# A change to a kernel

A Trainium2 kernel in raw Bass. Each change is traced through the code before it is run; then its result is given, and at the end why.

## The inputs

From the reference program:

~~~python
kernel_name = 'mk_hybrid_d1_jaxref_r8_9cba43'
~~~

The reference program's inputs, by name, type and shape:

~~~text
L0_attn_a_x: float32 [32, 256, 128]
L0_attn_a_Wq: float32 [128, 128]
L0_attn_a_Wk: float32 [128, 128]
L0_attn_a_Wv: float32 [128, 128]
L0_attn_a_Walpha: float32 [128, 16]
L0_attn_a_Wbeta: float32 [128, 16]
L0_attn_a_A_log: float32 [16]
L0_attn_a_dt_bias: float32 [16]
L0_attn_a_Wgate: float32 [128, 128]
L0_attn_a_Wout: float32 [128, 128]
L0_attn_a_rms_w: float32 [8]
L0_attn_b_W_qkv: float32 [128, 384]
L0_attn_b_W_q_lsr: float32 [16, 8, 32]
L0_attn_b_W_k_lsr: float32 [16, 8, 32]
L0_attn_b_lsr_core: float32 [16, 32]
L0_attn_b_W_o: float32 [128, 128]
L0_ffn_Wg: float32 [128, 8]
L0_ffn_W1: float32 [8, 128, 512]
L0_ffn_b1: float32 [8, 512]
L0_ffn_W2: float32 [8, 512, 128]
L0_ffn_b2: float32 [8, 128]
~~~

## The kernel

This version passes the check below. Parts that the changes do not touch are left out, as marked.

~~~python
import math
from contextlib import ExitStack
import concourse.bass as bass
from concourse import mybir
F32 = mybir.dt.float32
F16 = mybir.dt.float16
BF16 = mybir.dt.bfloat16
ALU = mybir.AluOpType
ACT = mybir.ActivationFunctionType
AX_X = mybir.AxisListType.X
P = 128
E = 128
H = 16
D = E // H
B = 32
T = 256
HG = 4
HL = H // HG
TC = 16
NC = T // TC
Q = 4
W = TC * B
SD = HL * D * D
LN_EPS = 1e-5
# ... lines 25 to 44 stand in the diff
OQ = 4
class Semaphores:
    def __init__(self, nc):
        self.nc, self.stack, self.all = nc, ExitStack(), []
    def get(self, name):
        self.all.append(self.stack.enter_context(self.nc.semaphore(name)))
        return self.all[-1]
    def release(self):
        with self.nc.Block() as block:
            @block.gpsimd
            def _(pool):
                for s in self.all:
                    pool.sem_clear(s)
        self.stack.close()
def setup_masks(nc, ctx, ident, head_ones):
    masks = ctx.enter_context(nc.semaphore("masks"))
    with nc.Block() as block:
        @block.gpsimd
        def _(pool):
            pool.memset(ident[:, :], 0.0).then_inc(masks, 1)
            pool.memset(head_ones[:, :], 1.0).then_inc(masks, 1)
            pool.wait_ge(masks, 2)
            pool.affine_select(out=ident[:, :], in_=ident[:, :], compare_op=ALU.not_equal, fill=1.0, base=0,
                               pattern=[[-1, P]], channel_multiplier=1).then_inc(masks, 1)
            ho = head_ones[:, :].rearrange("p (h d) -> p h d", d=D)
            pool.affine_select(out=ho, in_=ho, compare_op=ALU.is_ge, fill=0.0, base=0,
                               pattern=[[-D, H], [0, D]], channel_multiplier=1).then_inc(masks, 1)
            pool.wait_ge(masks, 4)
            pool.affine_select(out=ho, in_=ho, compare_op=ALU.is_ge, fill=0.0, base=D - 1,
                               pattern=[[D, H], [0, D]], channel_multiplier=-1).then_inc(masks, 1)
def scan(nc, ctx, A, ident, head_ones, bank, folding, raw):
    with ExitStack() as tmp:
        def sb(name, shape, dt=F32):
            return tmp.enter_context(nc.sbuf_tensor(name, shape, dt))
        def sem(name):
            return ctx.enter_context(nc.semaphore(name))
        ps_t, ps_k, ps_q, ps_d, ps_a, ps_g, ps_n, ps_o = bank
        eps_ln = sb("eps_ln", [P, 1])
        eps_rms = sb("eps_rms", [P, 1])
        one = sb("one", [P, 1])
        floor, minus_floor = sb("floor", [P, 1]), sb("minus_floor", [P, 1])
        wout_rms = sb("wout_rms", [P, E])
        k_bias = sb("k_bias", [P, 1])
        q_bias = sb("q_bias", [P, 1])
        wk, wq, wv, wg, wab, wout = (sb(n, [P, E]) for n in ("wk", "wq", "wv", "wg", "wab", "wout"))
        rmsw = sb("rmsw", [P, 1])
        dt_row = sb("dt_row", [1, P])
        ones_row = sb("ones_row", [1, W])
        pick_k = sb("pick_k", [P, P])
        pick_q = sb("pick_q", [P, P])
        a_log = sb("a_log", [P, HL])
        neg_a = sb("neg_a", [P, HL])
        xin = [sb(f"xin{p}", [P, Q, E]) for p in range(2)]
        xres = [sb(f"xres{p}", [P, Q, E]) for p in range(2)]
        x1 = [sb(f"x1_{p}", [P, Q, E]) for p in range(2)]
        center = sb("center", [P, P])
        mean_ones = sb("mean_ones", [P, P])
        xT, xsq, xlog, xrinv, xn = (sb(n, [P, W]) for n in ("xT", "xsq", "xlog", "xrinv", "xn"))
        ksq, qsq, aS, qR = (sb(n, [P, W]) for n in ("ksq", "qsq", "aS", "qR"))
        sums, slog = (sb(n, [P, TC, 2 * HL]) for n in ("sums", "slog"))
        krinv, qrinv, bk, bkk = (sb(n, [P, TC, HL]) for n in ("krinv", "qrinv", "bk", "bkk"))
        vS = sb("vS", [P, W])
        kS, qS, gE = ([sb(f"{n}{p}", [P, W]) for p in range(2)] for n in ("kS", "qS", "gE"))
        gabs, gexp, gln, glog, gsig, gR = (sb(n, [P, W]) for n in ("gabs", "gexp", "gln", "glog", "gsig", "gR"))
        kabS = [sb(f"kabS{p}", [P, W]) for p in range(2)]
        (zabs, u, s1, s2, zp, dlog, eb, eb1, mbeta) = (
            sb(n, [P, TC, HL]) for n in ("zabs", "u", "s1", "s2", "zp", "dlog", "eb", "eb1", "mbeta"))
        def held(at):
            return ps_d[:, at:at + TC * HL].rearrange("p (t h) -> p t h", h=HL)
        delta = ps_d[:, 0:HL * D]
        outer = ps_d[:, HL * D:HL * D + SD]
        poly, dtt, urec = (held(HL * D + SD + n * TC * HL) for n in range(3))
        alpha, mab = ([sb(f"{n}{p}", [P, TC, HL]) for p in range(2)] for n in ("alpha", "mab"))
        states = sb("states", [P, TC, SD])
        prod = [sb(f"prod{p}", [P, TC, HL * D, D + 1]) for p in range(2)]
        decayed = sb("decayed", [P, SD])
        sq = sb("sq", [P, TC, SD])
        osq = sb("osq", [P, W])
        olog, orinv, ounit, oE, og = (sb(n, [P, W]) for n in ("olog", "orinv", "ounit", "oE", "og"))
        consts = sem("consts")
# ... lines 125 to 137 left out
        prep_dve, post_dve, prep_act, post_act, prep_pe, post_pe, prep_pool, post_pool = (
            sem(n) for n in ("prep_dve", "post_dve", "prep_act", "post_act", "prep_pe", "post_pe",
                             "prep_pool", "post_pool"))
# ... lines 141 to 145 left out
        def prep_at(names, c, name):
            return c * len(names) + names.index(name) + 1
# ... lines 148 to 150 left out
        def run_chunks(eng, chunk):
            for i in range(NC // 2):
                for p in range(2):
                    chunk(i, p)
        def ahead(i, p):
            if isinstance(i, int) and i == NC // 2 - 1 and p:
                return None
            return (i, 1) if p == 0 else (i + 1, 0)
# ... lines 159 to 163 left out
        x1c = A["x1"].rearrange("b (c q l) e -> c l b q e", q=Q, l=4)
        block = tmp.enter_context(nc.Block())
        @block.sync
        def _(sp):
            def load(i, p):
                c = 2 * i + p
                wait(sp, prep_pe, prep_at(PREP_PE, c - 2, "xT") if not (isinstance(c, int) and c < 2) else 0)
                for l in range(4):
                    sp.dma_start(xin[p][32 * l:32 * l + 32, :, :], xc[c, l]).then_inc(x_in[p], 16)
            def load_res(i, p):
                c = 2 * i + p
                wait(sp, post_pe, prep_at(POST_PE, c - 2, "out") if not (isinstance(c, int) and c < 2) else 0)
                for l in range(4):
                    sp.dma_start(xres[p][32 * l:32 * l + 32, :, :], xc[c, l]).then_inc(x_res[p], 16)
            def store(i, p):
                c = 2 * i + p
                sp.wait_ge(post_act, prep_at(POST_ACT, c, "x1"))
                for l in range(4):
                    sp.dma_start(x1c[c, l], x1[p][32 * l:32 * l + 32, :, :]).then_inc(x1_out[p], 16)
# ... lines 183 to 195 left out
            def chunk(i, p):
                if i + 1 < NC // 2:
                    load(i + 1, p)
                if not (isinstance(i, int) and i == NC // 2 - 1 and p == 1):
# ... lines 200 to 202 left out
                if isinstance(i, int) and i == NC // 2 - 1 and p == 0:
# ... lines 204 to 207 left out
            store(NC // 2 - 1, 1)
            for p in range(2):
                sp.wait_ge(x1_out[p], 64 * (NC // 2))
        @block.gpsimd
        def _(pool):
# ... lines 213 to 223 left out
            pool.memset(states[:, TC - 1, :], 0.0).then_inc(consts, 1)
# ... lines 225 to 227 left out
            def prep(name, i, p):
                c = 2 * i + p
                g = nc.gpsimd
                if name == "beta_k":
                    pool.wait_ge(prep_dve, prep_at(PREP, c, "minus_beta"))
                    pool.wait_ge(prep_act, prep_at(PREP_ACT, c, "q_rinv"))
                    ins = g.tensor_tensor(bk[:, :, :], mbeta[:, :, :], krinv[:, :, :], ALU.mult)
                elif name == "beta_kk":
                    pool.wait_ge(prep_pool, prep_at(PREP_POOL, c, "beta_k"))
                    ins = g.tensor_tensor(bkk[:, :, :], bk[:, :, :], krinv[:, :, :], ALU.mult)
                elif name == "q_scaled":
                    pool.wait_ge(prep_dve, prep_at(PREP, c, "q_scan"))
                    ins = g.tensor_tensor(qS[p][:, :].rearrange("p (th i) -> p th i", i=D),
                                          qR[:, :].rearrange("p (th i) -> p th i", i=D),
                                          qrinv[:, :, :].rearrange("p t h -> p (t h)").unsqueeze(2)
                                          .to_broadcast([P, TC * HL, D]), ALU.mult)
                elif name == "beta_v":
                    pool.wait_ge(prep_pool, prep_at(PREP_POOL, c, "beta_k"))
                    ins = g.tensor_tensor(prod[p][:, :, :, D].rearrange("p t (h i) -> p (t h) i", i=D),
                                          vS[:, :].rearrange("p (th i) -> p th i", i=D),
                                          bk[:, :, :].rearrange("p t h -> p (t h)").unsqueeze(2)
                                          .to_broadcast([P, TC * HL, D]), ALU.mult)
                elif name == "minus_alpha_beta":
                    pool.wait_ge(prep_act, prep_at(PREP_ACT, c, "alpha"))
                    pool.wait_ge(prep_pool, prep_at(PREP_POOL, c, "beta_kk"))
                    ins = g.tensor_tensor(mab[p][:, :, :], alpha[p][:, :, :], bkk[:, :, :], ALU.mult)
                else:
                    pool.wait_ge(prep_pool, prep_at(PREP_POOL, c, "minus_alpha_beta"))
                    ins = g.tensor_tensor(kabS[p][:, :].rearrange("p (th i) -> p th i", i=D),
                                          kS[p][:, :].rearrange("p (th i) -> p th i", i=D),
                                          mab[p][:, :, :].rearrange("p t h -> p (t h)").unsqueeze(2)
                                          .to_broadcast([P, TC * HL, D]), ALU.mult)
                ins.then_inc(prep_pool, 1)
            def gate(i, p):
                c = 2 * i + p
                pool.wait_ge(prep_act, prep_at(PREP_ACT, c, "gate_rows"))
                if c >= 2:
                    pool.wait_ge(post_pool, prep_at(POST_POOL, c - 2, "o_gated"))
                nc.gpsimd.tensor_tensor(gE[p][:, :], gR[:, :], gsig[:, :], ALU.mult).then_inc(gated, 1)
            def post(name, i, p):
                c = 2 * i + p
                if name == "o_unit":
                    pool.wait_ge(post_act, prep_at(POST_ACT, c, "o_rinv"))
                    ins = nc.gpsimd.tensor_tensor(ounit[:, :], oE[:, :], orinv[:, :], ALU.mult)
                else:
                    pool.wait_ge(post_pool, prep_at(POST_POOL, c, "o_unit"))
                    if not (isinstance(c, int) and c == 0):
                        pool.wait_ge(post_pe, prep_at(POST_PE, c - 1, "out"))
                    ins = nc.gpsimd.tensor_tensor(og[:, :], ounit[:, :], gE[p][:, :], ALU.mult)
                ins.then_inc(post_pool, 1)
            for name in PREP_POOL:
                prep(name, 0, 0)
            def chunk(i, p):
                c = 2 * i + p
                for t in range(TC):
                    pool.wait_ge(state_ready, c * TC + t + 1)
                    if t == 0:
                        pool.wait_ge(prep_pool, prep_at(PREP_POOL, c, "q_scaled"))
                    if t % (TC // OQ) == 0 and behind(i, p):
                        pool.wait_ge(o_sums, OQ * (c - 1) + t // (TC // OQ) + 1)
                    qb = qS[p][:, 32 * t:32 * t + 32].rearrange("p (h j) -> p h j", h=HL).unsqueeze(2)
                    nc.gpsimd.tensor_tensor(
                        sq[:, t, :].rearrange("p (h i j) -> p h i j", h=HL, i=D),
                        states[:, t, :].rearrange("p (h i j) -> p h i j", h=HL, i=D),
                        qb.to_broadcast([P, HL, D, D]), ALU.mult).then_inc(sq_ready, 1)
                    if t == GATE_STEP:
                        gate(i, p)
                    if behind(i, p):
                        for name in POST_POOL:
                            if POST_POOL_STEP[name] == t:
                                post(name, *behind(i, p))
                    if ahead(i, p):
                        for name in PREP_POOL:
                            if PREP_POOL_STEP[name] == t:
                                prep(name, *ahead(i, p))
            run_chunks(pool, chunk)
            for name in POST_POOL:
                post(name, NC // 2 - 1, 1)
        @block.tensor
        def _(pe):
            def turn(i, p):
                c = 2 * i + p
                pe.wait_ge(x_in[p], 64 * (i + 1))
                if c > 0:
                    pe.wait_ge(prep_dve, prep_at(PREP, c - 1, "ab_scan"))
# ... lines 313 to 326 stand in the diff
                c = 2 * i + p
                pe.wait_ge(prep_dve, prep_at(PREP, c, "xn"))
                if isinstance(c, int) and c == 0:
                    pe.wait_ge(weights, 16 * 7)
                    pe.wait_ge(wv_negated, 1)
                for w, ps in ((wv, ps_n), (wk, ps_k), (wq, ps_q)):
                    nc.tensor.matmul(ps[:, :], w[:, :], xn[:, :], start=True, stop=True).then_inc(prep_pe, 1)
            def gates(i, p):
                nc.tensor.matmul(ps_g[:, :], wg[:, :], xn[:, :], start=True, stop=True).then_inc(prep_pe, 1)
            def decays_and_norms(i, p):
                c = 2 * i + p
                if c == 0:
                    pe.wait_ge(picked, 2)
                nc.tensor.matmul(ps_t[:, :], wab[:, :], xn[:, :], start=True, stop=False)
                nc.tensor.matmul(ps_t[:, :], dt_row[:, :], ones_row[:, :], start=False, stop=False)
                pe.wait_ge(prep_act, prep_at(PREP_ACT, c, "k_sq"))
                nc.tensor.matmul(ps_t[:, :], pick_k[:, :], ksq[:, :], start=False, stop=False)
                pe.wait_ge(prep_act, prep_at(PREP_ACT, c, "q_sq"))
                nc.tensor.matmul(ps_t[:, :], pick_q[:, :], qsq[:, :], start=False, stop=True).then_inc(prep_pe, 1)
            def o_sum(i, p, n):
                c = 2 * i + p
                w = TC // OQ
                if n == 0 and behind(i, p):
                    pe.wait_ge(post_dve, c)
                pe.wait_ge(sq_ready, c * TC + (n + 1) * w)
                sv = sq[:, n * w:(n + 1) * w, :].rearrange("p t (hi j) -> p (t hi) j", j=D)
                for j in range(D):
                    ins = nc.tensor.matmul(ps_a[:, P * n:P * n + P], ident[:, :], sv[:, :, j],
                                           start=(j == 0), stop=(j == D - 1))
                ins.then_inc(o_sums, 1)
            def o_norm(i, p):
                c = 2 * i + p
                pe.wait_ge(post_act, prep_at(POST_ACT, c, "o_sq"))
                nc.tensor.matmul(ps_o[:, :], head_ones[:, :], osq[:, :], start=True, stop=True).then_inc(post_pe, 1)
            def out_proj(i, p):
                c = 2 * i + p
                pe.wait_ge(post_pool, prep_at(POST_POOL, c, "o_gated"))
                pe.wait_ge(post_act, prep_at(POST_ACT, c, "o_log"))
                pe.wait_ge(x_res[p], 64 * (i + 1))
                nc.tensor.matmul(ps_o[:, :], ident[:, :], xres[p][:, :, :].rearrange("p q e -> p (q e)"),
                                 start=True, stop=False)
                for q in range(Q):
                    ins = nc.tensor.matmul(ps_o[:, P * q:P * q + P], og[:, P * q:P * q + P], wout_rms[:, :],
# ... lines 370 to 384 stand in the diff
                    prep(*ahead(i, p))
                if behind(i, p):
                    bi, bp = behind(i, p)
                    if not (isinstance(i, int) and i == 0):
                        pe.wait_ge(post_act, prep_at(POST_ACT, 2 * bi + bp - 1, "x1"))
                    o_norm(bi, bp)
                if ahead(i, p):
                    decays_and_norms(*ahead(i, p))
                    gates(*ahead(i, p))
                o_sum(i, p, 0)
# ... lines 395 to 403 stand in the diff
            pe.wait_ge(post_act, prep_at(POST_ACT, NC - 2, "x1"))
            o_norm(NC // 2 - 1, 1)
            folding.scores(pe)
            folding.product(pe)
            out_proj(NC // 2 - 1, 1)
        @block.scalar
        def _(act):
            for g in range(HG):
                nc.scalar.dma_start(a_log[32 * g:32 * g + 32, :],
                                    A["A_log"][HL * g:HL * g + HL].partition_broadcast(32)).then_inc(per_head, 16)
            act.wait_ge(consts, 14)
            nc.scalar.preload_act_table_set("natural_log_exp_and_others")
            act.wait_ge(per_head, 16 * HG)
            nc.scalar.activation(neg_a[:, :], a_log[:, :], ACT.Exp).then_inc(neg_a_exp, 1)
            def prep(name, i, p):
                c = 2 * i + p
                def need(s, names, what):
                    act.wait_ge(s, prep_at(names, c, what))
                aview = aS[:, :].rearrange("p (t r) -> p t r", t=TC)
                if name == "xT":
                    need(prep_pe, PREP_PE, "xT")
                    ins = nc.scalar.activation(xT[:, :], ps_t[:, :], ACT.Copy)
                elif name == "x_sq":
                    need(prep_pe, PREP_PE, "xc")
                    ins = nc.scalar.activation(xsq[:, :], ps_k[:, :], ACT.Square)
                elif name == "x_log":
                    need(prep_pe, PREP_PE, "var")
                    ins = nc.scalar.activation(xlog[:, :], ps_q[:, :], ACT.Ln, bias=eps_ln[:, :])
                elif name == "x_rinv":
                    need(prep_act, PREP_ACT, "x_log")
                    ins = nc.scalar.activation(xrinv[:, :], xlog[:, :], ACT.Exp, scale=-0.5)
                elif name == "k_sq":
                    need(prep_pe, PREP_PE, "k")
                    ins = nc.scalar.activation(ksq[:, :], ps_k[:, :], ACT.Square)
                elif name == "q_sq":
                    need(prep_pe, PREP_PE, "q")
                    ins = nc.scalar.activation(qsq[:, :], ps_q[:, :], ACT.Square)
                elif name == "gate_abs":
                    need(prep_pe, PREP_PE, "g")
                    ins = nc.scalar.activation(gabs[:, :], ps_g[:, :], ACT.Abs)
                elif name == "gate_exp":
                    need(prep_act, PREP_ACT, "gate_abs")
                    ins = nc.scalar.activation(gexp[:, :], gabs[:, :], ACT.Exp, scale=-1.0)
                elif name == "gate_ln":
                    need(prep_act, PREP_ACT, "gate_exp")
                    ins = nc.scalar.activation(gln[:, :], gexp[:, :], ACT.Ln, bias=one[:, :])
                elif name == "gate_sig":
                    need(prep_dve, PREP, "gate_log")
                    if not (isinstance(c, int) and c == 0):
                        act.wait_ge(gated, c)
                    ins = nc.scalar.activation(gsig[:, :], glog[:, :], ACT.Exp)
                elif name == "gate_rows":
                    ins = nc.scalar.activation(gR[:, :], ps_g[:, :], ACT.Copy)
                elif name == "n_relu":
                    need(prep_dve, PREP, "ab_scan")
                    ins = nc.scalar.activation(sums[:, :, :], aview[:, :, 2 * HL:4 * HL], ACT.Relu, bias=minus_floor[:, :])
                elif name == "n_log":
                    need(prep_act, PREP_ACT, "n_relu")
                    ins = nc.scalar.activation(slog[:, :, :], sums[:, :, :], ACT.Ln, scale=float(2 ** LOG_SHIFT), bias=floor[:, :])
                elif name in ("k_rinv", "q_rinv"):
                    need(prep_act, PREP_ACT, "n_log")
                    at, dst, bias = (0, krinv, k_bias) if name[0] == "k" else (HL, qrinv, q_bias)
                    ins = nc.scalar.activation(dst[:, :, :], slog[:, :, at:at + HL], ACT.Exp, scale=-0.5, bias=bias[:, :])
                elif name == "z_abs":
                    need(prep_dve, PREP, "ab_scan")
                    ins = nc.scalar.activation(zabs[:, :, :], aview[:, :, 0:HL], ACT.Abs)
                elif name == "u":
                    need(prep_act, PREP_ACT, "z_abs")
                    ins = nc.scalar.activation(u[:, :, :], zabs[:, :, :], ACT.Exp, scale=-1.0)
                elif name == "beta_exp":
                    need(prep_dve, PREP, "ab_scan")
                    ins = nc.scalar.activation(eb[:, :, :], aview[:, :, HL:2 * HL], ACT.Exp, scale=-1.0)
                elif name == "alpha":
                    need(prep_dve, PREP, "decay_log")
                    ins = nc.scalar.activation(alpha[p][:, :, :], dlog[:, :, :], ACT.Exp)
                ins.then_inc(prep_act, 1)
            def post(name, i, p):
                c = 2 * i + p
                if name == "o_sq":
                    act.wait_ge(post_dve, prep_at(POST, c, "o_rows"))
                    ins = nc.scalar.activation(osq[:, :], oE[:, :], ACT.Square)
                elif name == "o_log":
                    act.wait_ge(post_pe, prep_at(POST_PE, c, "o_norm"))
                    ins = nc.scalar.activation(olog[:, :], ps_o[:, :], ACT.Ln, scale=1.0 / D, bias=eps_rms[:, :])
                elif name == "x1":
                    act.wait_ge(post_pe, prep_at(POST_PE, c, "out"))
                    if not (isinstance(c, int) and c < 2):
                        act.wait_ge(x1_out[p], 64 * i)
                    ins = nc.scalar.activation(x1[p][:, :, :].rearrange("p q e -> p (q e)"), ps_o[:, :], ACT.Copy)
                else:
                    act.wait_ge(post_act, prep_at(POST_ACT, c, "o_log"))
                    ins = nc.scalar.activation(orinv[:, :], olog[:, :], ACT.Exp, scale=-0.5)
# ... lines 496 to 501 stand in the diff
                    wait(act, state_ready, c * TC + t)
                    if t == 0:
                        act.wait_ge(prep_act, prep_at(PREP_ACT, c, "alpha"))
                    for h in range(HL):
                        ins = nc.scalar.activation(decayed[:, 64 * h:64 * h + 64],
                                                   states[:, (t - 1) % TC, 64 * h:64 * h + 64],
                                                   ACT.Copy, scale=alpha[p][:, t, h:h + 1])
                    ins.then_inc(decay_ready, 1)
                    if behind(i, p):
                        for name in POST_ACT:
                            if POST_ACT_STEP[name] == t:
# ... lines 513 to 520 stand in the diff
        @block.vector
        def _(dve):
            dve.wait_ge(consts, 14)
            for n, pick in enumerate((pick_k, pick_q)):
                at = 2 * HL + n * HL
                nc.vector.tensor_copy(pick[:, :].rearrange("p (g r) -> p g r", g=HG)[:, :, at:at + HL],
                                      head_ones[:, :].rearrange("p (g h d) -> p g h d", g=HG, h=HL)[:, :, :, 0]).then_inc(picked, 1)
            nc.vector.tensor_scalar(center[:, :], ident[:, :], -1.0 / E, None, ALU.add).then_inc(centered, 1)
            def prep(name, i, p):
                c = 2 * i + p
                def need(what):
                    dve.wait_ge(prep_dve, prep_at(PREP, c, what))
                def act_did(what):
                    dve.wait_ge(prep_act, prep_at(PREP_ACT, c, what))
                def pe_did(what):
                    dve.wait_ge(prep_pe, prep_at(PREP_PE, c, what))
                aview = aS[:, :].rearrange("p (t r) -> p t r", t=TC)
                def hl(x):
                    return x.unsqueeze(1).to_broadcast([P, TC, HL])
                v = nc.vector
                if name == "xn":
                    act_did("x_rinv")
                    ins = v.tensor_tensor(xn[:, :], ps_k[:, :], xrinv[:, :], ALU.mult)
                elif name == "v_scan":
                    pe_did("v")
                    ins = v.transpose(vS[:, :], ps_n[:, :])
                elif name == "ab_scan":
                    pe_did("ab")
                    ins = v.transpose(aS[:, :], ps_t[:, :])
                elif name == "k_scan":
                    act_did("k_sq")
# ... lines 552 to 557 stand in the diff
                    ins = v.scalar_tensor_tensor(glog[:, :], ps_g[:, :], 0.0, gln[:, :], ALU.min, ALU.subtract)
                elif name == "beta_den":
                    act_did("beta_exp")
                    ins = v.tensor_scalar(eb1[:, :, :], eb[:, :, :], -1.0, -1.0, ALU.mult, ALU.add)
                elif name == "minus_beta":
                    need("beta_den")
                    ins = v.reciprocal(mbeta[:, :, :], eb1[:, :, :])
                elif name == "z_pos":
                    need("ab_scan")
                    ins = v.tensor_scalar(zp[:, :, :], aview[:, :, 0:HL], 0.0, None, ALU.max)
                elif name == "u_plus_2":
                    act_did("u")
                    ins = v.tensor_scalar(poly[:, :, :], u[:, :, :], 2.0, None, ALU.add)
                elif name == "u_rec":
                    need("u_plus_2")
                    ins = v.reciprocal(urec[:, :, :], poly[:, :, :])
                elif name == "s":
                    need("u_rec")
                    ins = v.tensor_tensor(s1[:, :, :], u[:, :, :], urec[:, :, :], ALU.mult)
                elif name == "s2":
                    need("s")
                    ins = v.tensor_tensor(s2[:, :, :], s1[:, :, :], s1[:, :, :], ALU.mult)
                elif name == "h15":
                    need("s2")
                    ins = v.tensor_scalar(poly[:, :, :], s2[:, :, :], 1.0 / 15, None, ALU.mult)
                elif name[0] == "h" and name[1:].isdigit():
                    n = int(name[1:])
                    need(f"h{n + 2}")
                    ins = v.scalar_tensor_tensor(poly[:, :, :], poly[:, :, :], 1.0 / n, s2[:, :, :], ALU.add, ALU.mult)
                elif name == "log1p":
                    need("h3")
                    ins = v.scalar_tensor_tensor(poly[:, :, :], poly[:, :, :], 1.0, s1[:, :, :], ALU.add, ALU.mult)
                elif name == "dt":
                    need("log1p")
                    ins = v.scalar_tensor_tensor(dtt[:, :, :], poly[:, :, :], 2.0, zp[:, :, :], ALU.mult, ALU.add)
                elif name == "decay_log":
                    need("dt")
                    ins = v.tensor_tensor(dlog[:, :, :], dtt[:, :, :], hl(neg_a[:, :]), ALU.mult)
                ins.then_inc(prep_dve, 1)
            def post(name, i, p):
                c = 2 * i + p
                dve.wait_ge(o_sums, OQ * (c + 1))
                nc.vector.transpose(oE[:, :], ps_a[:, :]).then_inc(post_dve, 1)
            for name in PREP:
                if name == "v_scan":
                    dve.wait_ge(per_head, 16 * HG)
                    dve.wait_ge(neg_a_exp, 1)
                    nc.vector.tensor_scalar(neg_a[:, :], neg_a[:, :], -1.0, None, ALU.mult).then_inc(neg_a_ready, 1)
                    dve.wait_ge(neg_a_ready, 1)
                    dve.wait_ge(weights, 16 * 7)
                    nc.vector.tensor_scalar(wv[:, :], wv[:, :], -1.0, None, ALU.mult).then_inc(wv_negated, 1)
                prep(name, 0, 0)
            dve.wait_ge(out_weights, 16 * (1 + H))
            nc.vector.tensor_scalar(wout_rms[:, :], wout[:, :], rmsw[:, 0:1], None, ALU.mult).then_inc(wout_ready, 1)
            LINKS = 3
            def chunk(i, p):
                c = 2 * i + p
                def side(slot):
                    if behind(i, p):
                        for name in POST:
                            if POST_SLOT[name] == slot:
                                post(name, *behind(i, p))
                    if ahead(i, p):
                        for name in PREP:
                            if PREP_SLOT[name] == slot:
                                prep(name, *ahead(i, p))
                v = nc.vector
                for t in range(TC):
                    prev = states[:, (t - 1) % TC, :]
                    base = (c * TC + t) * LINKS
                    kt = kS[p][:, 32 * t:32 * t + 32].rearrange("p (h j) -> p h j", h=HL).unsqueeze(2) \
                        .to_broadcast([P, HL, D, D])
                    def hij(x):
                        return x.rearrange("p (h i j) -> p h i j", h=HL, i=D)
                    wait(dve, state_ready, c * TC + t)
                    if t == 0:
                        dve.wait_ge(prep_pool, prep_at(PREP_POOL, c, "k_scaled"))
                    v.tensor_tensor(prod[p][:, t, :, 0:D].rearrange("p (h i) j -> p h i j", h=HL), hij(prev),
                                    kabS[p][:, 32 * t:32 * t + 32].rearrange("p (h j) -> p h j", h=HL).unsqueeze(2)
                                    .to_broadcast([P, HL, D, D]), ALU.mult).then_inc(chain, 1)
# ... lines 638 to 647 left out
                    dve.wait_ge(decay_ready, c * TC + t + 1)
                    if behind(i, p) and t % (TC // OQ) == 0:
                        dve.wait_ge(sq_ready, (c - 1) * TC + t + TC // OQ)
# ... lines 651 to 654 left out
            for name in POST:
                post(name, NC // 2 - 1, 1)
# ... lines 657 to 686 left out
        self.before = sb("before", [P, P], F16)
# ... lines 688 to 781 left out
def ffn(nc, ctx, A, X, ident, bank, name, src=None, dst=None, early=None):
    with ExitStack() as tmp:
# ... lines 784 to 789 left out
        xn = [sb(f"xn{p}", [P, Q, E]) for p in range(2)]
# ... lines 791 to 794 left out
        xT = [sb(f"xT{p}", [P, W]) for p in range(2)]
# ... lines 796 to 941 left out
        def _(pe):
            def turn_tokens(i, p):
# ... lines 944 to 947 left out
                for q in range(Q):
                    ins = nc.tensor.transpose(bank[6 * p][:, P * q:P * q + P], xn[p][:, q, :], ident[:, :])
                ins.then_inc(xTp, 1)
            def logits_of(i, p):
# ... lines 952 to 955 left out
                for q in range(Q):
                    ins = nc.tensor.matmul(bank[1 + p][:, NX * q:NX * q + NX], xT[p][:, P * q:P * q + P], X.wgate[:, :],
# ... lines 958 to 983 left out
            def turn(i, p):
                j, b = AHEAD * i + p, p % 2
                pe.wait_ge(fetched[p], 32 * (turns(p) * calls + i + 1))
                if not early(j):
                    pe.wait_ge(x_low, j - 1)
                for r in range(BR):
                    ins = nc.tensor.transpose(ps_x[b][:, P * r:P * r + P], xs[p][:, r, :], ident[:, :])
                ins.then_inc(xT_ps, 1)
# ... lines 992 to 1016 left out
            turn(0, 0)
            turn(0, 1)
            def step(i, p, half):
# ... lines 1020 to 1022 left out
                if within(i, p, 2):
                    turn(*on_by(i, p, 2))
# ... lines 1025 to 1031 left out
        def _(act):
# ... lines 1033 to 1040 left out
            def copy(i, p):
# ... lines 1042 to 1045 left out
                nc.scalar.activation(xT[p][:, :], bank[6 * p][:, :], ACT.Copy).then_inc(xTr, 1)
                act.wait_ge(xnr, g + 1)
                nc.scalar.dma_start(normt[g], xn[p][:, :, :]).then_inc(xn_kept[p], 16)
# ... lines 1049 to 1116 left out
        def _(dve):
# ... lines 1118 to 1131 left out
            def normalise(i, p):
# ... lines 1133 to 1137 left out
                for q in range(Q):
                    ins = v.tensor_scalar(xn[p][:, q, :],
# ... lines 1140 to 1297 left out
TB = T // P
# ... lines 1299 to 1315 left out
class Folding:
# ... lines 1317 to 1326 left out
        self.core = sb("core", [P, DL])
# ... lines 1328 to 1339 left out
    def loads(self, sp):
        A = self.A
# ... lines 1342 to 1359 left out
    def turn(self, pe):
        t = self.nc.tensor
        pe.wait_ge(self.cored, 1)
        t.transpose(self.ps_lq[0:DL, 0:P], self.lq[:, :], self.ident[:, :])
        t.transpose(self.ps_lk[0:DL, 0:P], self.lk[:, :], self.ident[:, :])
        t.transpose(self.ps_wq[:, 0:P], self.wqkv[:, 0:P], self.ident[:, :]).then_inc(self.turned, 1)
# ... lines 1366 to 1419 left out
FRONT_DVE_AT = dict(add00=1, add01=1, add10=6, add11=6, stats0=8, stats1=8, aggr0=8, aggr1=8, xn0=12, xn1=12, x_low=15)
FRONT_ACT_AT = dict(rstd_log=9, rstd=9, x_high=14)
FRONT_PE_AT = 13
PROJ_PE_AT = dict(q01=1, q23=4, k01=6, k23=8, v=12)
PROJ_ACT_AT = dict(q01=1, q23=4, k01=6, k23=9, v=12)
PROJ_DVE_AT = dict(q01=2, q23=5, k01=7, k23=10, v=13)
MAXI_SECOND_AT = dict(larger1=0, high1=0, low1=0, rows1=3)
MAXI_FIRST_AT = dict(larger0=9, high0=9, low0=9, rows0=11)
TURN_SECOND_AT, TURN_FIRST_AT = 2, 10
TAIL_DVE_AT = dict(rec=4, yn=4, out=8)
# ... lines 1430 to 1440 left out
PS_X = dict(q01=0, q23=1, k01=1, k23=1, v=1)
FIRST_TWO = [(0, "q01"), (0, "q23"), (1, "q01"), (0, "k01"), (1, "q23"), (0, "k23"), (1, "k01"), (0, "v"), (1, "k23"), (1, "v")]
def attention(nc, ctx, A, X, experts, ident, bank):
    with ExitStack() as tmp:
# ... lines 1445 to 1457 left out
        xn = sb("xn", [P, TB, E])
# ... lines 1459 to 1595 left out
        def _(pe):
            mm = nc.tensor.matmul
            def front(i, p):
# ... lines 1599 to 1602 left out
                for k in range(TB):
                    ins = nc.tensor.transpose(xbank(b, 0)[:, P * k:P * k + P], (xn_next if b == 1 else xn)[:, k, :], ident[:, :])
# ... lines 1605 to 1822 left out
        def _(dve):
# ... lines 1824 to 1826 left out
            def front(name, i, p):
# ... lines 1828 to 1847 left out
                elif name.startswith("xn"):
                    if b < 3:
                        dve.wait_ge(front_act, at(FRONT_ACT, b, "rstd"))
                    else:
                        dve.wait_ge(front_dve, front_at(b, "scale"))
                        ins = v.scalar_tensor_tensor(xn[:, k, :], x_all[:, b * TB + k, :], mv[:, k, 0:1],
# ... lines 1854 to 1857 left out
                    ins = v.tensor_scalar((xn_next if b == 1 else xn)[:, k, :], x_all[:, b * TB + k, :], mv[:, k, 0:1], rstd[:, k:k + 1],
# ... lines 1859 to 1958 left out
            def step(i, p):
                for h in range(H):
# ... lines 1961 to 1980 left out
                    if later(i, p, 3):
                        for name in FRONT_DVE:
                            if FRONT_DVE_AT[name] == h and name[:2] != "xn":
# ... lines 1984 to 1988 left out
def build(nc, A):
    with ExitStack() as ctx:
# ... lines 1991 to 1999 left out
        with ExitStack() as early:
# ... lines 2001 to 2005 left out
            ffn(nc, ctx, A, experts, ident, bank, "ffn1", A["x1"], early=raw)
        attention(nc, ctx, A, heads, experts, ident, bank)
        ffn(nc, ctx, A, experts, ident, bank, "ffn2", dst=A["out"])
INPUTS = dict(x="L0_attn_a_x", Wq="L0_attn_a_Wq", Wk="L0_attn_a_Wk", Wv="L0_attn_a_Wv", Walpha="L0_attn_a_Walpha",
# ... lines 2010 to 2014 left out
def kernel(**inputs):
# ... lines 2016 to 2020 left out
    for name, long_name in INPUTS.items():
        a = np.ascontiguousarray(inputs[long_name])
        arrays[f"in_{name}"] = a
        A[name] = nc.dram_tensor(f"in_{name}", a.shape, mybir.dt.from_np(a.dtype), kind="ExternalInput").ap()
    A["x1"] = nc.dram_tensor("x1", (B, T, E), F32).ap()
    A["normed"] = nc.dram_tensor("normed", (B * T, E), F32).ap()
    A["slots"] = nc.dram_tensor("slots", (NJ * BS, E), F32).ap()
    A["out"] = nc.dram_tensor("out", (B, T, E), F32, kind="ExternalOutput").ap()
# ... lines 2029 to 2031 left out
~~~

## The check

Each version is built for the chip and then run in the instruction-level simulator with its race detector on. The run must end, and the outputs must be finite and agree with the reference within bounds. A version can fail by a data race, a semaphore race, a deadlock, NaN or inf, wrong values, a read of memory that it has not written, or a refusal by the build. The simulator fills memory that was never written with NaN and refuses most reads of bytes that still belong to an earlier tile.

## Change 1, to the kernel above

~~~diff
--- before.py
+++ after.py
@@ -25,20 +25,20 @@
 RMS_EPS = 1e-6
 LOG_SHIFT = 20
 PREP_SLOT = dict(
-    xn=16, v_scan=22, k_scan=24, q_scan=28, ab_scan=32, z_pos=33, u_plus_2=36, u_rec=37, beta_den=38, minus_beta=39,
-    s=40, s2=41, h15=42, h13=43, h11=44, h9=45, h7=46, h5=47, h3=48, log1p=49, dt=50, decay_log=51, gate_log=52)
+    xn=13, v_scan=18, k_scan=20, q_scan=24, ab_scan=28, z_pos=29, u_plus_2=32, u_rec=33, beta_den=34, minus_beta=35,
+    s=36, s2=37, h15=38, h13=39, h11=40, h9=41, h7=42, h5=43, h3=44, log1p=45, dt=46, decay_log=47, gate_log=52)
 PREP = sorted(PREP_SLOT, key=PREP_SLOT.get)
 POST = ["o_rows"]
-POST_SLOT = dict(o_rows=20)
-PREP_ACT_STEP = dict(xT=0, x_sq=1, x_log=2, x_rinv=3, k_sq=5, q_sq=6, z_abs=8, u=8, beta_exp=8, n_relu=9, n_log=9,
-                     k_rinv=9, q_rinv=9, gate_abs=10, gate_exp=11, gate_ln=12, alpha=13, gate_sig=14, gate_rows=15)
+POST_SLOT = dict(o_rows=17)
+PREP_ACT_STEP = dict(xT=-1, x_sq=0, x_log=2, x_rinv=2, k_sq=4, q_sq=5, z_abs=7, u=7, beta_exp=7, n_relu=8, n_log=8,
+                     k_rinv=8, q_rinv=8, gate_abs=10, gate_exp=11, gate_ln=12, alpha=12, gate_sig=14, gate_rows=15)
 PREP_ACT = list(PREP_ACT_STEP)
-POST_ACT_STEP = dict(o_sq=5, o_log=7, o_rinv=7, x1=14)
+POST_ACT_STEP = dict(o_sq=4, o_log=6, o_rinv=6, x1=14)
 POST_ACT = list(POST_ACT_STEP)
-PREP_POOL_STEP = dict(beta_k=10, beta_kk=10, beta_v=11, q_scaled=12, minus_alpha_beta=13, k_scaled=13)
+PREP_POOL_STEP = dict(beta_k=9, beta_kk=9, beta_v=12, minus_alpha_beta=13, k_scaled=13, q_scaled=14)
 GATE_STEP = 5
 PREP_POOL = list(PREP_POOL_STEP)
-POST_POOL_STEP = dict(o_unit=8, o_gated=9)
+POST_POOL_STEP = dict(o_unit=10, o_gated=11)
 POST_POOL = list(POST_POOL_STEP)
 PREP_PE = ["xT", "xc", "var", "v", "k", "q", "ab", "g"]
 POST_PE = ["o_norm", "out"]
@@ -313,14 +313,18 @@
                 for q in range(Q):
                     ins = nc.tensor.transpose(ps_t[:, P * q:P * q + P], xin[p][:, q, :], ident[:, :])
                 ins.then_inc(prep_pe, 1)
-            def center_and_square(i, p):
+            def center_rows(i, p):
                 c = 2 * i + p
                 if c == 0:
                     pe.wait_ge(centered, 1)
                 else:
-                    pe.wait_ge(prep_dve, prep_at(PREP, c - 1, "q_scan"))
+                    pe.wait_ge(prep_dve, prep_at(PREP, c - 1, "k_scan"))
                 pe.wait_ge(prep_act, prep_at(PREP_ACT, c, "xT"))
                 nc.tensor.matmul(ps_k[:, :], center[:, :], xT[:, :], start=True, stop=True).then_inc(prep_pe, 1)
+            def variance(i, p):
+                c = 2 * i + p
+                if c > 0:
+                    pe.wait_ge(prep_dve, prep_at(PREP, c - 1, "q_scan"))
                 pe.wait_ge(prep_act, prep_at(PREP_ACT, c, "x_sq"))
                 nc.tensor.matmul(ps_q[:, :], mean_ones[:, :], xsq[:, :], start=True, stop=True).then_inc(prep_pe, 1)
             def prep(i, p):
@@ -370,15 +374,17 @@
                                            start=False, stop=(q == Q - 1))
                 ins.then_inc(post_pe, 1)
             turn(0, 0)
-            center_and_square(0, 0)
+            center_rows(0, 0)
+            variance(0, 0)
             prep(0, 0)
             decays_and_norms(0, 0)
             gates(0, 0)
             turn(0, 1)
+            center_rows(0, 1)
             pe.wait_ge(wout_ready, 1)
             def chunk(i, p):
                 if ahead(i, p):
-                    center_and_square(*ahead(i, p))
+                    variance(*ahead(i, p))
                 if behind(i, p):
                     o_sum(*behind(i, p), OQ - 1)
                 if ahead(i, p):
@@ -395,9 +401,11 @@
                 o_sum(i, p, 1)
                 if behind(i, p):
                     out_proj(*behind(i, p))
+                if i + 1 < NC // 2:
+                    turn(i + 1, p)
                 o_sum(i, p, 2)
                 if i + 1 < NC // 2:
-                    turn(i + 1, p)
+                    center_rows(i + 1, p)
             run_chunks(pe, chunk)
             o_sum(NC // 2 - 1, 1, OQ - 1)
             folding.turn(pe)
@@ -496,6 +504,7 @@
                 ins.then_inc(post_act, 1)
             for name in PREP_ACT:
                 prep(name, 0, 0)
+            prep("xT", 0, 1)
             def chunk(i, p):
                 c = 2 * i + p
                 for t in range(TC):
@@ -513,8 +522,10 @@
                                 post(name, *behind(i, p))
                     if ahead(i, p):
                         for name in PREP_ACT:
-                            if PREP_ACT_STEP[name] == t:
+                            if name != "xT" and PREP_ACT_STEP[name] == t:
                                 prep(name, *ahead(i, p))
+                    if t == TC - 1 and i + 1 < NC // 2:
+                        prep("xT", i + 1, p)
             run_chunks(act, chunk)
             for name in POST_ACT:
                 post(name, NC // 2 - 1, 1)
@@ -552,6 +563,8 @@
                     ins = v.transpose(kS[p][:, :], ps_k[:, :])
                 elif name == "q_scan":
                     act_did("q_sq")
+                    if c > 0:
+                        dve.wait_ge(prep_pool, prep_at(PREP_POOL, c - 1, "q_scaled"))
                     ins = v.transpose(qR[:, :], ps_q[:, :])
                 elif name == "gate_log":
                     act_did("gate_ln")
~~~

### Trace

1. The diff, hunk by hunk.
 - Tables: `PREP_SLOT` values drop by 3 or 4 (`gate_log` stays). `o_rows` moves 20 to 17. ACT steps move earlier, `xT` becomes -1, `x_log` 2, `alpha` 12. In `PREP_POOL`, `q_scaled` moves from fourth to last. `o_unit`/`o_gated` go to 10/11.
 - PE: `center_and_square` splits into `center_rows` (xT, ps_k) and `variance` (xsq, ps_q), with waits on `k_scan` and `q_scan` of c-1.
 - PE prologue and chunk: `center_rows(0,1)` is added early; a chunk opens with `variance`.
 - PE chunk tail: `turn(i+1,p)` precedes `o_sum(2)`, and `center_rows(i+1,p)` follows it.
 - ACT: `prep("xT",0,1)` in the prologue, `prep("xT",i+1,p)` at t=15.
 - DVE: `q_scan` waits for `q_scaled` of c-1.

2. Every `prep_at` needs issue order equal to list order. DVE `PREP` is sorted by slot; the order of names is unchanged: xn, v_scan, k_scan, q_scan, ab_scan, ..., decay_log, gate_log. Slots up to 52 imply at least 53 slots over 16 steps; the calls to `side` are left out, but the old table already used every residue mod 4 within 36 to 52.

3. ACT order: the steps read -1, 0, 2, 2, 4, 5, 7, 7, 7, 8, 8, 8, 8, 10, 11, 12, 12, 14, 15, so they are monotone. Chunk 0 issues x_sq(1) to gate_rows(1), then at t=15, after that loop, xT(2). The prologue issued all of chunk 0 and xT(1). Chunk 13 (i=6, p=1) issues xT(15); chunks 14 and 15 issue none. Each of 16 chunks gets each name once, in order. The step of -1 never equals t, so with or without the `name != "xT"` test there are no duplicates.

4. PE order against `PREP_PE`: the prologue gives chunk 0's eight, then xT(1), xc(1). Chunk 0 gives var(1), v, k, q, ab, g of 1, then xT(2), xc(2). Chunk 13 ends with xc(15); chunk 14 does var(15) onward. The order matches.

5. Is ps_k safe under the earlier `center_rows(c+2)` in chunk c? It waits `prep_dve` for `k_scan(c+1)`, whose code has `act_did("k_sq")`. So both readers of k(c+1), the ACT Square and the DVE transpose, are finished, and xn(c+1) precedes. Then x_sq(c+2) waits xc, xn(c+2) waits x_rinv, and the k matmul waits `xn`. For c=1 the wait names k_scan(0). Closed.

6. Is ps_q safe? `variance(c)` waits `q_scan(c-1)`, and q_scan waited q_sq; x_log waits `var`; the q matmul waits xn, after x_rinv, after x_log. Closed.

7. ps_t: `turn(c+2)` waits `ab_scan(c+1)`, the last reader. It still follows ab(c+1) on PE, so `prep_pe` values hold. The next writer, `decays_and_norms(c+2)`, comes after `center_rows(c+2)` waited ACT's xT(c+2), so ps_t has been copied out. Closed.

8. The single buffers xT and xsq. xT(c+2) is written after `need(prep_pe, PREP_PE, "xT")`, a PE increment after xc(c+1), the last reader. The Trainium skill's TensorE page says matmuls complete in program order, so the count covers it. x_sq(c+1) waits xc(c+1), which follows var(c). xrinv is rewritten after var(c+1), which waited q_scan(c), after xn(c). xn(c+1) follows x_rinv(c+1), after var(c+1), after g(c). Closed.

9. `q_scaled` now comes after `k_scaled`, so DVE's t=0 wait on `k_scaled` no longer covers it. What was covered: qR, and qrinv. qR: `q_scan(c)` has the new wait on `q_scaled(c-1)`. qrinv: ACT's q_rinv(c+1) follows n_relu(c+1), which needs ab_scan(c+1), later in PREP than q_scan(c+1), which waited q_scaled(c). Both close.

10. The other buffers behind `k_scaled`: vS and prod column D belong to beta_v; mbeta, krinv, bk, bkk, alpha, mab[p] and kS[p] are read by names before or at k_scaled. All remain covered by the t=0 wait. The output of `q_scaled`, qS[p], is rewritten by q_scaled(c+1) at Pool step 14 of chunk c, last read by sq in chunk c-1. At t=12 Pool waited `o_sums` for 4(c-1)+4, which needs every sq of c-1. Pool's own readers wait at t=0 for `q_scaled` of c. Its reads have qrinv ready through beta_k's wait on q_rinv. Closed.

11. `o_unit` later, `o_rows` earlier: can oE be overwritten early? o_rows(c-1) in chunk c waits `o_sums` 4c, so all 16 sq of chunk c-1; o_gated(c-2) at step 11 of chunk c-1 waited o_unit(c-2) before sq t=12 was issued. Closed. orinv(c-1) follows o_norm(c-1), after out_proj(c-2), which waited o_gated(c-2). gE[p] is guarded by the o_gated(c-2) wait, done in chunk c-1 step 11 before `gate(c)` at step 5 of chunk c. Closed.

12. gR and ps_g: gate_sig(c+1) waits `gated` c+1, then gate_rows writes gR. gates(c+1) follows the wait on k_sq(c+1), later than gate_rows(c) on ACT, and xn(c+1), later than gate_log(c) on DVE. aS is rewritten after ab(c+1), which waited q_sq(c+1), later than ACT's reads for c. Closed.

13. Deadlock, a middle chunk c=5. PE: var(6) needs x_sq(6) at ACT step 0 and q_scan(5); o_sum(4,3) needs sq 80; prep(6) needs xn(6) at slot 13, about t=3; o_norm(4) needs o_sq at ACT step 4, which needs o_rows at slot 17, t=4, needing o_sums 20, already issued by PE. ACT issues the step's decay before o_sq, so DVE does not stall. k_scan slot 20 needs k_sq, step 4; q_scan 24 needs q_sq, step 5, and Pool step 14 of the previous chunk; ab_scan 28 needs ab, after o_norm; u_plus_2 at 32 needs u, step 7. decay_log 47 (t=11) feeds alpha at 12, gate_ln 12 feeds gate_log at 52 (t=13), which feeds gate_sig 14. In step 12 gate_ln precedes alpha, and decay_log does not need gate_log.

14. The tail: PE out_proj(4) needs Pool step 11; turn(7) needs its load and ab_scan(6); o_sum(5,2) needs sq 92; center_rows(7) needs ACT xT(7) at t=15. ACT reaching t=15 needs state_ready 95, and DVE in chunk 5 needs only chunk 4's sq counts, served by Pool without PE's pending work. SP issues the load of c+2 in chunk c, gated by turn(c). Its other lines are left out, but stores wait for x1, which needs out_proj, ahead of `turn`. No cycle.

15. Prologue: turn(0,1) waits ab_scan(0); ACT xT(1) comes after gate_rows(0); center_rows(0,1) waits k_scan(0) and xT(1), then wout_ready, set by DVE after its own prologue. q_scan(0) skips the new wait (`c > 0`). Pool's k_scaled(0) needs alpha(0), which ACT reaches before gate_sig. No cycle.

16. Forecast: no fault found. The riskiest access is the qrinv and qR reuse after `q_scaled` left the cover of `k_scaled`; the line `dve.wait_ge(prep_pool, prep_at(PREP_POOL, c - 1, "q_scaled"))` closes both. Only omitted lines, such as the slot calls, leave doubt.

Verdict before the run: it passes the check (chance of passing: 88 in 100).

### Result

The version passed the check.

## Why change 1 passed

A near version failed with a data race:

~~~text
RaceCondition: Single-core race (core 0)
WRITE(qR) without proper synchronization with prior op READ(qR) which is Pool instruction #40, but this WRITE is only synchronized with Pool instructions through #39.
Prior Instruction I-404 :  PL TensorTensor wait:S[prep_dve]>=4 out=[dt.float32@qS0_set:[[512, 128], [1, 512]]] in=[dt.float32@qR_set:[[512, 128], [1, 512]], dt.float32@qrinv_set:[[64, 128], [1, 64], [0, 8]]] op=AluOpType.mult  update:S[prep_pool]++1
Current Instruction I-4651 : DVE StreamTranspose wait:S[prep_act]>=25 out=[dt.float32@qR_set:[[512, 128], [1, 512]]] in=[dt.float32@bank2_set:[[512, 128], [1, 512]]]  update:S[prep_dve]++1
~~~

From that version to this one:

~~~diff
--- before.py
+++ after.py
@@ -564,4 +564,6 @@
                 elif name == "q_scan":
                     act_did("q_sq")
+                    if c > 0:
+                        dve.wait_ge(prep_pool, prep_at(PREP_POOL, c - 1, "q_scaled"))
                     ins = v.transpose(qR[:, :], ps_q[:, :])
                 elif name == "gate_log":
~~~

The change moves `q_scaled` from fourth to last in `PREP_POOL`. Before it, `q_scaled` stood ahead of `k_scaled`, so DVE's t=0 wait on `k_scaled` of a chunk also counted that chunk's read of `qR`. With the new order that count stops one Pool increment short.

The near version shows this. Its write waits only `prep_act` >= 25, which is 19 + 6, or `q_sq` of chunk 1. The prior read, which waits `prep_dve` >= 4, is `q_scaled` of chunk 0, Pool instruction #40. DVE was ordered only through #39, likely `k_scaled`, which now comes just before it.

The passing version adds `dve.wait_ge(prep_pool, prep_at(PREP_POOL, c - 1, "q_scaled"))` before the transpose into `qR`. For chunk 1 that is a count of 6.

The same line protects `qrinv`: `q_rinv` of chunk c follows `n_relu`, which waits `ab_scan`, issued after `q_scan`. The rule comes from the message: a write must be ordered after the earlier read by another engine. The code supplies the order through semaphore counts. The simulator pass says nothing of a run on a chip, which was not run.

The trace in hindsight. The forecast was right. Step 9 decided it: it names the lost cover of `k_scaled` and the new wait, and the message confirms the pair on `qR`. Step 14 is false in "DVE in chunk 5 needs only chunk 4's sq counts": DVE also waits `decay_ready`, `o_sums` 20 for `o_rows`, and the PE, ACT, DVE and Pool counts of its prep names. The PE work that DVE itself waits for among these is issued before the tail; ACT's decay at t=15 also follows x1 at step 14, which waits for out_proj(4), first in the tail, but that needs only Pool step 11, `o_log` and `x_res`, so no cycle follows. Step 1 is false in listing `x_log` 2 among the ACT steps that move: it stood at 2 before, and the five gate steps also stay; nothing later rests on this. Steps 2 and 13 rested on a guess of four slots per step, since the `side` calls are left out; step 14 also leaned on unseen SP lines. The pass settles the doubt about deadlock for the run.

To carry over. When a name moves past the one whose semaphore count another engine waits on, list every buffer the moved instruction reads and find a wait that still covers each before its next write, including writes covered only through a chain of engines.
